# A change to a kernel

A Trainium2 kernel in raw Bass. Each change is traced through the code before it is run; then its result is given, and at the end why.

## The inputs

From the reference program:

~~~python
kernel_name = 'mk_gnn_preln_d4_gnn_r32_3cae65'
~~~

The reference program's inputs, by name, type and shape:

~~~text
x: float32 [3125, 128]
src: int32 [50000]
dst: int32 [50000]
edge_attr_64: float32 [50000, 64]
edge_weight: float32 [50000]
L0_gnn_fc_w: float32 [128, 128]
L0_gnn_fc_b: float32 [128]
L0_gnn_conv_w: float32 [2, 128, 128]
L0_gnn_conv_b: float32 [2, 128]
L0_gnn_bn_gamma: float32 [3, 128]
L0_gnn_bn_beta: float32 [3, 128]
L1_gnn_W_node: float32 [128, 128]
L1_gnn_W_edge: float32 [128, 64]
L1_gnn_a: float32 [4, 96]
L2_gnn_Wq: float32 [128, 128]
L2_gnn_bq: float32 [128]
L2_gnn_Wk: float32 [128, 128]
L2_gnn_bk: float32 [128]
L2_gnn_Wv: float32 [128, 128]
L2_gnn_bv: float32 [128]
L2_gnn_Wo: float32 [128, 128]
L2_gnn_bo: float32 [128]
L3_gnn_Wt: float32 [2, 128, 128]
L3_gnn_bt: float32 [2, 128]
L3_gnn_Wg: float32 [2, 128]
L3_gnn_bg: float32 [2]
~~~

## The kernel

This version passes the check below. Parts that the changes do not touch are left out, as marked.

~~~python
import concourse.bass as bass
from concourse import mybir
from contextlib import ExitStack
F32 = mybir.dt.float32
BF16 = mybir.dt.bfloat16
I32 = mybir.dt.int32
U32 = mybir.dt.uint32
U8 = mybir.dt.uint8
ALU = mybir.AluOpType
ACT = mybir.ActivationFunctionType
AX = mybir.AxisListType.X
P = 128
D = 128
# ... lines 14 to 16 left out
NP = NB * P
# ... lines 18 to 25 left out
TILES = (E // P + NB + 15) // 16 * 16
G = 8
FIRSTS = 640
PACK = 8
PAIRS = TILES // (2 * G)
ITEMS = FIRSTS + TILES
PACKS = ITEMS // PACK
CHUNK_T = TILES // 4
GROUPS = TILES // G
SLOTS = 2 * G + 1
RING = 4
ITERS = GROUPS // RING
# ... lines 38 to 42 left out
PACKS_A_GROUP = 3
# ... lines 44 to 47 left out
C_FIELDS, C_PICKS = 4, 8
# ... lines 49 to 53 left out
PASSES = ["sum", "sum", "part", "part", "block", "block"]
# ... lines 55 to 59 left out
def groups_before(k, kinds):
    return sum(GROUPS for q in PASSES[:k] if q in kinds)
def deep_rows(k, g):
    return 16 * G * (sum((GROUPS - 1 - g % DEEP) // DEEP + 1 for q in range(1, k)) + 1)
def bite_loads(m):
    return row_loads(4, -4) + 32 * (m // (2 * 4) + 1)
def parts_before(k):
    return groups_before(min(k, 4), ("sum",)) + (PACKS + 1) * max(k - 4, 0)
def row_loads(k, g):
    return 16 * (GROUPS // 4 * sum(1 for q in PASSES[:k] if q == "part") + g // 4 + 1)
# ... lines 70 to 78 left out
def eights(eng, peeled):
    for g in range(LONG * peeled):
        yield g, g % LONG, g // LONG
    with eng.Fori(peeled, GROUPS // LONG, 1) as i:
        for u in range(LONG):
            yield LONG * i + u, u, i
    for g in range(GROUPS // LONG * LONG, GROUPS):
        yield g, g % LONG, g // LONG
def long_loads(slot, i):
    return 16 * G * (i + 1)
def bites(k):
    firsts = FIRSTS // PACK
    order = []
    for q in range(GROUPS):
        order += list(range(firsts * q // GROUPS, firsts * (q + 1) // GROUPS)) + [firsts + q]
    return enumerate(order, PACKS * (k - 4))
def packs(g, u, i):
    if not isinstance(g, int):
        return [(PACKS_A_GROUP * (LONG * i + u - FIRST_PACK) + r, r) for r in range(PACKS_A_GROUP)]
    return [(PACKS_A_GROUP * (g - FIRST_PACK) + r, r) for r in range(PACKS_A_GROUP if g >= FIRST_PACK else 0)]
# ... lines 99 to 109 left out
def pair_there(p):
    return not isinstance(p, int) or 0 <= p < PAIRS
def there(g, before=GROUPS):
    return not isinstance(g, int) or 0 <= g < before
def gnn_kernel(nc, x, src, dst, edge_attr, edge_weight, fc_w, fc_b, conv_w, conv_b, bn_gamma, bn_beta,
               W_node, W_edge, a_vec, Wq, bq, Wk, bk, Wv, bv, Wo, bo, Wt, bt, Wg, bg, out):
    ctx = ExitStack()
    with ctx:
# ... lines 118 to 123 left out
        dst_dram = nc.dram_tensor("dst_dram", (GROUPS, G * P), BF16).ap()
        tab_dram = [nc.dram_tensor(f"tab{k}_dram", (N, WIDTH[k]), F32).ap() for k in range(4)]
        items_dram = nc.dram_tensor("items_dram", (P, ITEMS * P), U8).ap()
# ... lines 127 to 140 left out
        FT = pool2[:, 13104 - NP:13104]
        arena = sb("arena", [P, 3 * NB * D + NB * 8 + 2 * TILES * H])
        big = arena[:, 0:3 * NB * D + NB * 8]
        ZT = big[:, 0:NP]
        HT = big[:, NP:2 * NP]
        TAB = big[:, 2 * NP:2 * NP + NB * AW].rearrange("p (b f) -> p b f", b=NB)
        QKV = big[:, 0:3 * NP].rearrange("p (b f) -> p b f", b=NB)
# ... lines 148 to 178 left out
        S = arena[:, 3 * NB * D + NB * 8:3 * NB * D + NB * 8 + TILES * H]
# ... lines 180 to 185 left out
        e_dst = FT[0:LANES, 0:COLS].bitcast(I32)
        e_src = FT[0:LANES, COLS:2 * COLS].bitcast(I32)
        e_w = FT[0:LANES, 2 * COLS:3 * COLS]
        e_int = FT[0:LANES, 3 * COLS:4 * COLS].bitcast(I32)
# ... lines 190 to 205 left out
        idx_u = ZT[:, NP - TILES:NP].bitcast(U32)
# ... lines 207 to 211 left out
        sortw = big[:, 2 * NP:2 * NP + 3 * G * P].bitcast(BF16).rearrange("p (u a t n) -> p u a t n", u=3, a=2, n=P)
        dgb, signs, permb = sortw[:, 0], sortw[:, 1], sortw[:, 2]
        rec3 = [FT[:, NP - TILES * REC // 2:NP].bitcast(BF16), ZT[:, 0:TILES * REC // 2].bitcast(BF16),
# ... lines 215 to 228 left out
        dcol = FT[:, 0:TILES]
        dT = FT[:, 512:1024]
        dTb = FT[:, 1024:1280].bitcast(BF16).rearrange("p (c e) -> p c e", e=P)
        spread = FT[:, 1280:1280 + P * H]
        dT4 = dT.rearrange("p (c e) -> p c e", e=P)
        steps_ = FT[:, 2304:2816].rearrange("p (c e) -> p c e", e=P)
# ... lines 235 to 251 left out
        iotab = fwd[:, P // 2:P].bitcast(BF16)
        onesw = full[:, 0:P // 2].bitcast(BF16)
        COUNTED = G * (P + NB)
        counts = [pool2[0:LANES, COUNTED // 2 * i:COUNTED // 2 * (i + 1)].bitcast(BF16) for i in range(12)]
        counts += [big[0:LANES, COUNTED // 2 * i:COUNTED // 2 * (i + 1)].bitcast(BF16) for i in range(8)]
        ohlo = [c[:, 0:G * P].rearrange("p (t n) -> p t n", n=P) for c in counts]
        ohhi = [c[:, G * P:COUNTED].rearrange("p (t n) -> p t n", n=NB) for c in counts]
        ohd = pool2[0:LANES, 0:COLS * KEYS // 2].bitcast(BF16).rearrange("p (c k) -> p c k", k=KEYS)
        ohs = big[0:LANES, 0:COLS * KEYS // 2].bitcast(BF16).rearrange("p (c k) -> p c k", k=KEYS)
        RUN = COLS // 4
        HS0 = COLS * KEYS // 2
        upto = pool2[:, HS0:HS0 + NB * RUN].rearrange("p (s g) -> p s g", g=RUN)
        resets = big[:, HS0:HS0 + NB * RUN].rearrange("p (s g) -> p s g", g=RUN)
        LOOK0 = HS0 + NB * RUN
        ohdF = [pool2[:, LOOK0 + 4 * LANES * i:LOOK0 + 4 * LANES * (i + 1)] for i in range(2)]
        e_key = ACC[0:LANES, 6 * COLS:7 * COLS]
        SMALL0 = 13104 - NP + 4 * COLS
        later = pool2[0:LANES, SMALL0:SMALL0 + 500].bitcast(BF16).rearrange("p (a e) -> p a e", e=LANES)
        picked = pool2[0:LANES, SMALL0 + 500:SMALL0 + 500 + BATCH * NB].rearrange("p (t s) -> p t s", s=NB)
        behind = pool2[0:LANES, SMALL0 + 900:SMALL0 + 900 + BATCH]
        looked = pool2[0:LANES, SMALL0 + 916:SMALL0 + 916 + BATCH]
        counted = [big[:, LOOK0 + 400 * i:LOOK0 + 400 * (i + 1)].rearrange("p (q j s) -> p q j s", q=4, j=4) for i in range(2)]
        quarter = pool2[:, SMALL0 + 1508:SMALL0 + 1512]
        identb = pool2[:, SMALL0 + 932:SMALL0 + 932 + P // 2].bitcast(BF16)
        same_key = pool2[:, SMALL0 + 996:SMALL0 + 996 + P]
        same_before = pool2[:, SMALL0 + 1124:SMALL0 + 1124 + P]
        key_before = pool2[:, SMALL0 + 1252:SMALL0 + 1252 + P]
        key_i = pool2[:, SMALL0 + 1380:SMALL0 + 1380 + P].bitcast(I32)
        within_tile = pool2[:, 0:7 * TILES // 2].bitcast(BF16).rearrange("p (i t) -> p i t", i=7)
        begun = pool2[:, 7 * TILES // 2:14 * TILES // 2].bitcast(BF16).rearrange("p (i t) -> p i t", i=7)
        tile_start = pool2[:, 7 * TILES:8 * TILES]
        first_tile = pool2[0:NB, 7344:7344 + NB]
        first_behind = pool2[0:NB, 7370:7383].bitcast(BF16)[:, 0:NB]
        pad_tile = pool2[0:1, 7384:7384 + FIRSTS - NB * NB]
        pad_behind = pool2[0:1, 7400:7408].bitcast(BF16)[:, 0:FIRSTS - NB * NB]
        later_block = pool2[0:1, 7408:7408 + TILES].bitcast(I32)
        bucket4 = pool2[:, SMALL0:SMALL0 + 4 * 28].rearrange("p (a s) -> p a s", a=4)
        span = pool2[:, SMALL0 + 112:SMALL0 + 162].rearrange("p (a s) -> p a s", a=2)
        span_i = pool2[:, SMALL0 + 162:SMALL0 + 187].bitcast(I32)
        full_ = pool2[:, SMALL0 + 262:SMALL0 + 287]
        none_ = pool2[:, SMALL0 + 287:SMALL0 + 287 + NB]
        quart = pool2[:, SMALL0 + 320:SMALL0 + 348].rearrange("p (a i) -> p a i", a=4)
        weigh2 = pool2[:, SMALL0 + 348:SMALL0 + 356].bitcast(BF16)[:, 0:14].rearrange("p (i a) -> p i a", a=2)
        chosen = ZT[:, 0:4 * FIRSTS // 2].bitcast(BF16).rearrange("p (c w) -> p c w", c=4)
        tile_of = ZT[:, 2048:2048 + FIRSTS]
        turned_fields = ZT[:, 2048:2048 + 6 * P].bitcast(BF16).rearrange("p (c a e) -> p c a e", c=4, a=3)
        fields = MT[:, 1216:1216 + 3 * TILES // 2].bitcast(BF16).rearrange("p (a t) -> p a t", a=3)
        field_i = MT[:, 1216 + 3 * TILES // 2:1216 + 5 * TILES // 2].bitcast(I32)
# ... lines 300 to 306 stand in the diff
        rest = big[:, NP:2 * NP]
        tail = arena[:, 3 * NB * D + NB * 8:3 * NB * D + NB * 8 + NP]
        where = MT[0:1, 0:2 * TILES].bitcast(I32)
        def high(ap):
            halves = ap.bitcast(BF16)
            (step, count) = halves.ap[-1]
            return bass.AP(halves.tensor, halves.offset + 1, [*halves.ap[:-1], [2 * step, count // 2]])
        newblk = sb("newblk", [P, 2, SLOTS * H + 1])
        psum = ctx.enter_context(nc.psum_tensor("psum", [P, 4096], F32))
        bank = [psum[:, 512 * i:512 * (i + 1)] for i in range(8)]
        rows8 = [rows[:, i] for i in range(RING)]
        rows8 += [ACC[:, G * D * i:G * D * (i + 1)].rearrange("p (t f) -> p t f", t=G) for i in range(3)]
        rows8 += [pool2[:, 2 * RING * G * D:(2 * RING + 1) * G * D].rearrange("p (t f) -> p t f", t=G)]
        OH8 = [OH[:, i] for i in range(RING)]
        OH8 += [arena[:, 3 * NB * D + NB * 8 + G * P * i:3 * NB * D + NB * 8 + G * P * (i + 1)].rearrange("p (t n) -> p t n", t=G) for i in range(RING)]
        s_iota = sem("s_iota")
        s_load_x = sem("s_load_x")
        s_load_a = sem("s_load_a")
        s_load_w = sem("s_load_w")
        s_load_e = sem("s_load_e")
        s_consts = sem("s_consts")
        s_abd0 = sem("s_abd0")
        s_tot = sem("s_tot")
        s_keys = sem("s_keys")
        s_both = sem("s_both")
        s_upto = sem("s_upto")
        s_base = sem("s_base")
        s_ohT = sem("s_ohT")
        s_ohTc = sem("s_ohTc")
        s_pairs = sem("s_pairs")
        s_later = sem("s_later")
        s_look = sem("s_look")
        s_picked = sem("s_picked")
        s_recz = sem("s_recz")
        s_resets = sem("s_resets")
        s_recf = sem("s_recf")
        s_pre = sem("s_pre")
        s_masked = sem("s_masked")
        s_placed = sem("s_placed")
        s_recbase = sem("s_recbase")
        s_recinit = sem("s_recinit")
        s_recdef = sem("s_recdef")
        s_uemm = sem("s_uemm")
        s_ue = sem("s_ue")
        s_ea = [sem(f"s_ea{i}") for i in range(2)]
        s_eaT = sem("s_eaT")
        s_eaTc = sem("s_eaTc")
        s_es = sem("s_es")
# ... lines 355 to 374 left out
        s_made = sem("s_made")
        s_zt = sem("s_zt")
# ... lines 377 to 403 left out
        s_itemp = sem("s_itemp")
        s_itemc = sem("s_itemc")
        s_kept_items = [sem(f"s_kept_items{i}") for i in range(PACKS_A_GROUP)]
# ... lines 407 to 485 left out
        def flow(*lanes):
            for slot in range(CHUNKS + max(lag for lag, _ in lanes)):
                for lag, work in lanes:
                    if 0 <= slot - lag < CHUNKS:
                        work(*T_CH[slot - lag])
# ... lines 491 to 493 left out
        def _(sp):
# ... lines 495 to 500 left out
            for part in range(3):
                for h in range(4):
                    sp.dma_start(abd[32 * h:32 * h + 32, 4 * part + h:4 * part + h + 1],
                                 a_vec[h, 32 * part:32 * part + 32].rearrange("(p o) -> p o", o=1)).then_inc(s_load_a, 16)
# ... lines 505 to 544 left out
            for k in range(1, 4):
# ... lines 546 to 551 left out
                if k == 1:
# ... lines 553 to 559 left out
                    for b in range(PACKS):
                        sp.wait_ge(s_itemc, C_PICKS + 2 * (b + 1))
                        sp.dma_start(items_dram[:, PACK * P * b:PACK * P * (b + 1)], packed[b % PACKS_A_GROUP]).then_inc(s_kept_items[b % PACKS_A_GROUP], 16)
                if k in HEADS:
                    n0 = groups_before(k, ("part",))
                    for g in range(GROUPS):
# ... lines 566 to 569 left out
            for b in range(PACKS_A_GROUP):
                sp.wait_ge(s_kept_items[b], 16 * ((PACKS - 1 - b) // PACKS_A_GROUP + 1))
            sp.wait_ge(s_turned, CHUNKS * TURNED[5] + 1)
            sp.dma_start(where, where_dram).then_inc(s_itemrow, 16)
            for k in (4, 5):
                for m, b in bites(k):
                    if m >= LONG:
                        sp.wait_ge(s_cast, m + 1 - LONG)
                    sp.dma_start(bite8[m % LONG], items_dram[:, PACK * P * b:PACK * P * (b + 1)]).then_inc(s_bite[m // 2 % 4], 16)
# ... lines 579 to 585 left out
        def _(pool):
# ... lines 587 to 606 left out
            for k in range(4):
# ... lines 608 to 610 left out
                for g in range(GROUPS):
                    if k == 0 and g == EARLY // G:
                        pool.wait_ge(s_idx, 2)
                    if k in HEADS:
                        to, landed = wide[k][:, g % DEEP], s_slot[g % DEEP]
                        if g >= DEEP:
                            pool.wait_ge(s_msg, groups_before(k, ("part",)) + g - DEEP + 1)
# ... lines 618 to 630 left out
        def _(act):
# ... lines 632 to 640 left out
            def positive(c, n):
                act.wait_ge(s_nodes, c + 1)
                f = FT[:, c * 512:c * 512 + n * P]
# ... lines 644 to 651 left out
            def turned(stage, func=ACT.Copy):
                def work(c, n):
                    g = before(stage, c, TURNED)
                    act.wait_ge(s_turned, g + 1)
                    nc.scalar.activation(FT[:, c * 512:c * 512 + n * P], bank[g % 2][:, 0:n * P], func).then_inc(s_ft, 1)
# ... lines 657 to 724 left out
            def sort_records():
# ... lines 726 to 730 left out
                for i in steps(act, PAIRS):
                    for half in range(2):
                        g = 2 * i + half
                        act.wait_ge(s_keyb, g + 1)
                        if not isinstance(i, int):
# ... lines 736 to 742 left out
                        if there(g - 1):
                            keep(g - 1, 1 - half)
                keep(GROUPS - 1, 1)
                act.wait_ge(s_perm, GROUPS)
                act.sem_inc(s_recs, 1)
            def item_tables():
                for c in range(4):
# ... lines 750 to 752 left out
                    nc.scalar.activation(turned_fields[0:CHUNK_T, c].rearrange("p a e -> p (a e)"), bank[7][0:CHUNK_T, 0:3 * P], ACT.Copy).then_inc(s_itemc, 1)
                for w in range(2):
                    for e in range(2):
                        act.wait_ge(s_itemp, P_FIELDS + 2 * w + e + 1)
                        lo, hi = 512 * w, min(512 * (w + 1), FIRSTS)
                        nc.scalar.activation(ends[e][:, lo:hi], bank[7][:, 0:hi - lo], ACT.Copy).then_inc(s_itemc, 1)
            def item_counts():
                def keep(b, slot, i, peeled):
                    for part in range(2):
                        act.wait_ge(s_itemp, P_PICKS + 2 * b + part + 1)
                        if part == 0 and not peeled:
                            act.wait_ge(s_kept_items[slot], 16 * i)
                        nc.scalar.activation(packed[slot][:, 512 * part:512 * (part + 1)], bank[7][:, :], ACT.Copy).then_inc(s_itemc, 1)
                act.wait_ge(s_dst, 32)
                for b in range(PACKS_A_GROUP):
                    keep(b, b, 0, True)
                with act.Fori(1, PACKS // PACKS_A_GROUP, 1) as i:
                    for u in range(PACKS_A_GROUP):
                        keep(PACKS_A_GROUP * i + u, u, i, False)
                for b in range(PACKS // PACKS_A_GROUP * PACKS_A_GROUP, PACKS):
                    keep(b, b % PACKS_A_GROUP, b // PACKS_A_GROUP, False)
# ... lines 774 to 780 left out
            def part_pass(k):
                n0 = groups_before(k, ("part",))
# ... lines 783 to 785 left out
                def transposed(g, half, slot, loads):
                    act.wait_ge(s_dstb[slot], loads)
                    if n0 or there(g - 2):
# ... lines 789 to 791 left out
                    nc.scalar.activation(o, dstb[:, slot, :, :].rearrange("p t n -> p (t n)"), ACT.Square,
# ... lines 793 to 795 left out
                def run_edges(p, which):
                    if p0 or there(p - 2):
                        act.wait_ge(s_full, p0 + p - 1)
                    nc.scalar.activation(rst2[:, which, :], etab[:, bass.ds(p, 1), :].rearrange("p a e -> p (a e)"), ACT.Copy).then_inc(s_rst, 1)
                def block_edges(p, which):
                    if p0 or there(p - 2):
# ... lines 802 to 804 left out
                def onehots(g, half):
                    if n0 or there(g - 2):
# ... lines 807 to 815 left out
                def exponents(p):
                    act.wait_ge(s_lm, p0 + p + 1)
                    if p0 or there(p - 1):
# ... lines 819 to 822 left out
                    for half in range(2):
                        if n0 or there(p - 1):
# ... lines 825 to 831 left out
                def leave(p, which, half):
                    act.wait_ge(s_osum, n0 + 2 * p + half + 1)
                    if p0 or there(p - 2):
# ... lines 835 to 840 left out
                def factors(p, which):
                    act.wait_ge(s_farg, p0 + p + 1)
                    if p0 or there(p - 1):
# ... lines 844 to 898 left out
            for layer in range(3):
                if layer == 0:
                    root()
                    flow((0, turned(0, ACT.Relu)), (1, only(0, root)), (1, made(0, cols[:, 0:1])))
                else:
                    if layer == 2:
                        item_tables()
                        item_counts()
                    flow((0, made(layer, cols[:, layer:layer + 1])))
                answer(bnv[:, 3:4], bnv[:, 2:3], ACT.Sqrt)
                act.wait_ge(s_bnv, layer + 1)
                for c, n in T_CH:
                    to = HT if layer == 0 else FT
                    nc.scalar.activation(to[:, c * 512:c * 512 + n * P], ZT[:, c * 512:c * 512 + n * P], ACT.Relu,
                                         scale=bnv[:, 5:6], bias=bnv[:, 6:7]).then_inc(s_relu, 1)
                if layer == 0:
# ... lines 915 to 928 left out
        def _(pe):
# ... lines 930 to 942 left out
            def make(stage, w):
                def work(c, n):
# ... lines 945 to 953 left out
                    nc.tensor.matmul(made_bank(stage, c)[:, 0:n * P], w, FT[:, c * 512:c * 512 + n * P], start=True, stop=True).then_inc(s_made, 1)
# ... lines 955 to 994 left out
            def spread_degrees(which):
                if which:
                    pe.wait_ge(s_sums, 3 * groups_before(len(PASSES), ("part",)))
# ... lines 998 to 1006 left out
            def products(c, n):
                pe.wait_ge(s_ft, before(4, c, TURNED) + 1)
                for h in range(0, n, 2):
# ... lines 1010 to 1012 left out
                    for q in range(min(2, n - h)):
                        b = 4 * c + h + q
                        last = nc.tensor.matmul(bank[4 + r % 4][:, 2 * D * q:2 * D * (q + 1)], FT[:, b * P:(b + 1) * P],
                                                wT[:, 2:4, :].rearrange("p a f -> p (a f)"), start=True, stop=True)
                    last.then_inc(s_qkv, 1)
            def queries():
                pe.wait_ge(s_kv, 2 * CHUNKS - 1)
                for c, n in T_CH:
                    if c >= 4:
                        pe.wait_ge(s_q, c - 3)
                    for q in range(n):
                        b = 4 * c + q
                        last = nc.tensor.matmul(bank[4 + c % 4][:, q * D:(q + 1) * D], FT[:, b * P:(b + 1) * P], wT[:, 1, :], start=True, stop=True)
# ... lines 1026 to 1076 left out
            def edge_transposes(g, half, buf):
                if there(g - 2):
# ... lines 1079 to 1083 left out
            def edge_products(g, half):
                pe.wait_ge(s_eaTc, g + 1)
                if there(g - 2):
# ... lines 1087 to 1119 left out
            for i in rounds(pe, COLS // G // 10):
                for r in range(5):
                    for step in range(4):
                        buf, kind = 4 * r + step, step % 2
                        pe.wait_ge(s_hoh, 2 * (20 * i + buf + 1))
                        for j in range(G):
                            first = isinstance(i, int) and i == 0 and buf < 2 and j == 0
                            final = isinstance(i, int) and i > 0 and buf >= 18 and j == G - 1
# ... lines 1128 to 1130 left out
            def sort_keys(g, half):
                pe.wait_ge(s_dg, g + 1)
                if there(g - 1):
# ... lines 1134 to 1140 left out
            def sort_products(g, half):
                pe.wait_ge(s_rk, g + 1)
                if there(g - 1):
                    pe.wait_ge(s_perm, g)
                for j in range(G):
                    for part in range(3):
                        last = nc.tensor.matmul(bank[2][:, REC * j:REC * (j + 1)], permb[:, half, j, :],
                                                rec3[part][:, bass.ds(REC * (G * g + j), REC)], start=(part == 0), stop=(part == 2))
# ... lines 1149 to 1173 left out
            def sum_pass(k):
                if k in IN_PSUM:
                    return long_pass(k)
                for i in steps(pe, ITERS):
                    for q in range(RING):
                        g = RING * i + q
                        pe.wait_ge(s_ohw, G * (g + 1))
                        if there(g - 2):
# ... lines 1182 to 1185 left out
                                                    rows[:, q, j, :], OH[:, q, j, :], start=True, stop=True)
                        last.then_inc(s_part, 1)
                        sort_keys(g, q % 2)
                        if there(g - 1):
                            sort_products(g - 1, 1 - q % 2)
                sort_products(GROUPS - 1, 1)
            def turn_fields(c):
                pe.wait_ge(s_itemv, V_FIELDS)
                if c:
                    pe.wait_ge(s_itemc, c)
                else:
                    pe.wait_ge(s_etab, (PAIRS + 3) // 4)
                for a in range(3):
                    last = nc.tensor.matmul(bank[7][0:CHUNK_T, P * a:P * (1 + a)], fields[:, a, CHUNK_T * c:CHUNK_T * (c + 1)], identw,
                                            start=True, stop=True)
                last.then_inc(s_itemp, 1)
            def pick_ends(w):
                pe.wait_ge(s_itemv, V_TILES)
                pe.wait_ge(s_itemrow, ROWS_THERE + 32)
                lo, hi = 512 * w, min(512 * (w + 1), FIRSTS)
                for e in range(2):
                    pe.wait_ge(s_itemc, C_FIELDS + 2 * w + e)
                    for c in range(4):
                        for a in ((0, 1) if e == 0 else (2,)):
                            last = nc.tensor.matmul(bank[7][:, 0:hi - lo], turned_fields[0:CHUNK_T, c, a, :], chosen[0:CHUNK_T, c, lo:hi],
                                                    start=(c == 0 and a != 1), stop=(e == 1 and c == 3))
                    if e == 0:
                        last = nc.tensor.matmul(bank[7][:, 0:hi - lo], onesw[0:1, :], behind_row[:, lo:hi], start=False, stop=True)
                    last.then_inc(s_itemp, 1)
            def pack_items(b, slot, part):
                if part == 0:
                    pe.wait_ge(s_itemv, V_TILES + 2 * b + 2)
                pe.wait_ge(s_itemc, C_PICKS + 2 * b + part)
                for j in range(4):
                    lo, hi = P * (4 * part + j), P * (4 * part + j + 1)
                    last = nc.tensor.matmul(bank[7][:, P * j:P * (j + 1)], onehots[slot][0][:, lo:hi], onehots[slot][1][:, lo:hi],
                                            start=True, stop=True)
                last.then_inc(s_itemp, 1)
            def clear_sums(k):
                pe.wait_ge(s_free, {1: 1, 4: 2, 5: 3}[k])
                for c, n in T_CH:
                    nc.tensor.matmul(bank[c][:, 0:n * P], zero[0:1, 0:P], zero[0:1, 0:n * P], start=True, stop=False)
            def close_sums():
                for c, _ in T_CH:
                    last = nc.tensor.matmul(bank[c][:, 0:1], zero[0:1, 0:P], zero[0:1, 0:1], start=False, stop=True)
                return last
            def long_pass(k):
                edge_columns()
# ... lines 1234 to 1242 stand in the diff
                        rounds_ = max(len(between), 1)
                        for j in range(G * r // rounds_, G * (r + 1) // rounds_):
                            last = nc.tensor.matmul(psum[:, bass.ds(vals[j] * P, P)], rows8[slot][:, j, :], OH8[slot][:, j, :],
                                                    start=False, stop=False)
                    if isinstance(g, int) and g == GROUPS - 1:
                        last = close_sums()
                    last.then_inc(s_part, 1)
                    if isinstance(g, int) and g < LONG:
                        if g == 0:
                            edge_lasts()
                        elif g <= (PAIRS + 7) // 8:
                            for c in range(2 * g - 2, min(2 * g, (PAIRS + 3) // 4)):
                                edge_steps(c)
                        elif g == 5:
                            for c in range(4):
                                turn_fields(c)
                        elif g == 6:
                            pick_ends(0)
                            pick_ends(1)
            def turn_sums(c, n):
                pe.wait_ge(s_weighted, before(7, c, SUMS) + 1)
                if c >= 2:
                    pe.wait_ge(s_nodes, c - 1)
                for q in range(n):
                    last = nc.tensor.transpose(bank[(7, 0)[c % 2]][:, q * P:(q + 1) * P], acc3[:, 4 * c + q, 0:D], ident[:, :])
                last.then_inc(s_itemp, 1)
            def item_regs(q, half):
                _, vals = nc.values_load_multi_w_load_instructions(
                    where[0:1, G * (2 * q + half):G * (2 * q + half + 1)], engines=[pe.engine], min_val=0, max_val=NB - 1,
                    skip_runtime_bounds_check_because="the table holds block numbers of at most NB - 1")
                return vals
            def q_of(b):
                return next(q for q in range(GROUPS) if b < FIRSTS // PACK * (q + 1) // GROUPS)
            def block_pass(k):
                table = big[:, 2 * NP:2 * NP + NB * AW]
                firsts = FIRSTS // PACK
                clear_sums(k)
                pe.wait_ge(s_itemrow, ROWS_THERE + 48)
                pe.wait_ge(s_table, CHUNKS * k)
                ahead = []
                for m, b in bites(k):
                    vals = ahead if b >= firsts else None
                    pe.wait_ge(s_cast, m + 1)
                    for j in range(PACK):
                        if not vals and j == 4 and b == firsts * q_of(b) // GROUPS:
                            ahead.append(item_regs(q_of(b), 0))
                        item, w = (bite32 if vals else bite16)[m % HELD][:, P * j:P * (j + 1)], PACK * b + j
                        if vals:
                            last = nc.tensor.matmul(psum[:, bass.ds(vals[1][j] * P, P)], item, table[:, bass.ds(vals[0][j] * AW, D)],
                                                    start=False, stop=False)
                        elif j == 0 or w < NB * NB:
                            d, of = min(w, NB * NB - 1) // NB, min(w, NB * NB - 1) % NB
                            for part in (table[:, of * AW:of * AW + D], rest[:, of * D:(of + 1) * D], tail[:, of * D:(of + 1) * D]):
                                last = nc.tensor.matmul(psum[:, d * P:(d + 1) * P], item, high(part), start=False, stop=False)
                    last.then_inc(s_part, 1)
                    if vals:
                        ahead = []
                    elif b + 1 == firsts * (q_of(b) + 1) // GROUPS:
                        ahead.append(item_regs(q_of(b), 1))
                close_sums().then_inc(s_part, 1)
            def part_pass(k):
                n0 = groups_before(k, ("part",))
                p0 = n0 // 2
                ww = WW[k]
                def fetch(g, half):
                    vals = block_regs(g)
                    pe.wait_ge(s_oht, n0 + g + 1)
                    if n0 or there(g - 2):
                        pe.wait_ge(s_prod, n0 + g - 1)
# ... lines 1312 to 1319 left out
                def turn_scores(p, sl):
                    pe.wait_ge(s_sg, n0 + 2 * p + 2)
                    if p0 or there(p - 1):
                        pe.wait_ge(s_lm, p0 + p)
                        pe.wait_ge(s_msg, n0 + 2 * p)
                    if p0 or there(p - 2):
# ... lines 1326 to 1330 left out
                def part_sums(g, half):
# ... lines 1332 to 1334 left out
                    if n0 or there(g - 1):
# ... lines 1336 to 1368 left out
            for layer in range(3):
                if layer == 0:
                    flow((0, turn(0)), (1, make(0, wfc[:, 0, :])))
                else:
                    flow((0, make(layer, wfc[:, layer, :])))
                flow((0, back(layer)))
                if layer == 0:
                    degree_rows()
                    spread_degrees(0)
                if layer < 2:
                    sum_pass(layer)
            flow((0, turn(3)), (1, make(3, wT[:, 0, :])), (1, side(3, FT, ust[:, :], 8)), (2, back(3)))
# ... lines 1381 to 1392 left out
        def _(dve):
# ... lines 1394 to 1566 left out
            for i in rounds(dve, COLS // G // 10):
                for r in range(5):
                    if there(i - 1):
# ... lines 1570 to 1582 left out
            ask()
            link(v.reciprocal(stat[:, 0, :], stat[:, 3, :]))
            link(v.tensor_scalar(stat[:, 1, :], hist[:, 0, :], 0.0, None, ALU.is_gt))
            link(v.tensor_tensor(dinv_in[:, :], stat[:, 0, :], stat[:, 1, :], ALU.mult))
            link(v.tensor_scalar(stat[:, 2, :], hist[:, 1, :], 1.0, None, ALU.max))
            ask()
            link(v.reciprocal(dinv_out[:, :], stat[:, 3, :]))
            dve.sem_inc(s_dinv, 1)
            def per_node(s):
                return s.unsqueeze(2).to_broadcast([P, NB, D])
            ft3 = FT[:, :].rearrange("p (b f) -> p b f", b=NB)
            def norm_stats(c, n, half=HALF):
                for b in range(4 * c, 4 * c + n):
                    queued(v.bn_stats(lnst[:, b, :], X[:, b, :]))
                dve.wait_ge(s_dve, done[0])
                for b in range(4 * c, 4 * c + n):
                    queued(v.bn_aggr(meanvar[:, b, :], lnst[:, b, :]))
                if c + 1 == half:
                    norm_ask(0, 4 * half)
                elif c + 1 == CHUNKS:
                    norm_ask(4 * half, NB)
                if c == half:
                    norm_answer(0, 4 * half)
                elif c + 1 == CHUNKS:
                    norm_answer(4 * half, NB)
            def norm_ask(lo, hi):
                dve.wait_ge(s_dve, done[0])
                link(v.tensor_scalar(stat[:, 2, lo:hi], meanvar[:, lo:hi, 1], EPS, None, ALU.add))
                dve.sem_inc(s_sq_in, 1)
                asked[0] += 1
            def norm_answer(lo, hi):
                dve.wait_ge(s_sq_out, asked[0])
                link(v.reciprocal(stat[:, 4, lo:hi], stat[:, 3, lo:hi]))
                for b in range(lo, hi):
                    v.tensor_scalar(HN[:, b, :], X[:, b, :], meanvar[:, b, 0:1], stat[:, 4, b:b + 1], ALU.subtract, ALU.mult).then_inc(s_normed, 1)
            def chunk_of(t, c, n):
                return t[:, 4 * c:4 * c + n, :]
            def turned_back(stage, c, n):
                g = before(stage, c, MADE)
                dve.wait_ge(s_back, g + 1)
                return back_bank(stage, c)[:, 0:n * P].rearrange("p (b f) -> p b f", b=n)
            def add_to_x(stage):
                def work(c, n):
                    of = turned_back(stage, c, n)
                    v.tensor_tensor(chunk_of(X, c, n), chunk_of(X, c, n), of, ALU.add).then_inc(s_taken, 1)
                    dve.wait_ge(s_taken, before(stage, c, MADE) + 1)
                    norm_stats(c, n)
                return work
# ... lines 1631 to 1636 stand in the diff
            def sorted_rows():
                dve.wait_ge(s_recs, 1)
                link(v.tensor_copy(idx_s[:, :], recS[:, :, R_SRC]))
                dve.sem_inc(s_idx, 1)
            def table_by_degree(stage):
                def work(c, n):
                    of = turned_back(stage, c, n)
                    v.tensor_tensor(TAB[:, 4 * c:4 * c + n, 0:D], of, dinv_in[:, 4 * c:4 * c + n].unsqueeze(2).to_broadcast([P, n, D]),
                                    ALU.mult).then_inc(s_taken, 1)
                    dve.wait_ge(s_taken, before(stage, c, MADE) + 1)
                    dve.sem_inc(s_table, 1)
                return work
            def residual(layer):
                def work(c, n):
                    dve.wait_ge(s_relu, CHUNKS * layer + c + 1)
                    h = HT[:, c * 512:c * 512 + n * P]
                    v.tensor_tensor(h, h, FT[:, c * 512:c * 512 + n * P], ALU.add).then_inc(s_hadd, 1)
                return work
            def head_table(c, n):
                of = turned_back(3, c, n)
                g = before(3, c, SIDE)
                v.tensor_copy(TAB[:, 4 * c:4 * c + n, 0:D], of).then_inc(s_taken, 1)
                dve.wait_ge(s_side, g + 1)
                scores = bank[2 + g % 2][:, 0:8 * n].rearrange("p (b f) -> p b f", b=n)
                queued(v.tensor_copy(chunk_of(at4, c, n), scores[:, :, 4:8]))
                v.tensor_copy(TAB[:, 4 * c:4 * c + n, D:D + 4], scores[:, :, 0:4]).then_inc(s_side_read, 1)
                dve.wait_ge(s_taken, before(3, c, MADE) + 1)
                dve.wait_ge(s_side_read, g + 1)
                dve.wait_ge(s_dve, done[0])
                dve.sem_inc(s_table, 1)
            def gated_table(stage):
                def work(c, n):
                    of = turned_back(stage, c, n)
                    g = before(stage, c, SIDE)
                    if stage == 7:
                        v.tensor_copy(chunk_of(HN, c, n), of).then_inc(s_gate_in, 1)
                    dve.wait_ge(s_side_read, g + 1)
                    v.tensor_tensor(stat[:, 7, 4 * c:4 * c + n], stat[:, 6, 4 * c:4 * c + n], dinv_out[:, 4 * c:4 * c + n], ALU.mult).then_inc(s_gate_out, 1)
                    dve.wait_ge(s_gate_out, g - CHUNKS + 1)
                    if stage == 7:
                        dve.wait_ge(s_gate_in, c + 1)
                    v.tensor_tensor(TAB[:, 4 * c:4 * c + n, 0:D], of, stat[:, 7, 4 * c:4 * c + n].unsqueeze(2).to_broadcast([P, n, D]),
                                    ALU.mult).then_inc(s_taken, 1)
                    dve.wait_ge(s_taken, before(stage, c, MADE) + 1)
                    whole = TAB[:, 4 * c:4 * c + n, 0:D]
                    link(v.tensor_tensor(feature_chunk(rest, c, n), whole, high(whole), ALU.subtract))
                    link(v.tensor_tensor(feature_chunk(tail, c, n), feature_chunk(rest, c, n), high(feature_chunk(rest, c, n)), ALU.subtract))
                    dve.sem_inc(s_table, 1)
# ... lines 1685 to 1708 left out
            def diagonals(g, half):
                if there(g - 2):
# ... lines 1711 to 1713 left out
            def permutations(g, half):
                dve.wait_ge(s_sign, G * (g + 1))
                if there(g - 2):
# ... lines 1717 to 1754 left out
                link(v.tensor_scalar(fields[:, 1, :], fields[:, 1, :], float(P), None, ALU.mult))
                link(v.tensor_copy(fields[:, 2, :], recS[:, :, R_DST]))
                dve.sem_inc(s_itemv, 1)
            def item_tiles():
                link(v.tensor_tensor(ends[0][:, FIRSTS:ITEMS], recS[:, :, R_SRC], later_behind[:, :], ALU.add))
                link(v.tensor_copy(ends[1][:, FIRSTS:ITEMS], recS[:, :, R_DST]))
                dve.wait_ge(s_itemrow, ROWS_THERE + 32)
                for c in range(4):
                    v.tensor_scalar(chosen[0:CHUNK_T, c, :], tile_of[0:CHUNK_T, :], -float(CHUNK_T * c), lane[0:CHUNK_T, 0:1],
                                    ALU.add, ALU.is_equal).then_inc(s_itemv, 1)
            def item_onehots(b, slot):
                dve.wait_ge(s_itemp, P_PICKS + 2 * (b - 3) + 2)
                for e in range(2):
                    for j in range(PACK):
                        last_ = v.tensor_scalar(onehots[slot][e][:, P * j:P * (j + 1)], iotab, ends[e][:, bass.ds(PACK * b + j, 1)], None, ALU.is_equal)
                    last_.then_inc(s_itemv, 1)
            def long_pass(k):
                parts = groups_before(k, ("sum",))
                def prepare(g, slot):
                    if there(g - LONG):
                        dve.wait_ge(s_part, parts + g - LONG + 1)
                    for j in range(G):
                        one = recS[:, bass.ds(G * g + j, 1), :].rearrange("p t r -> p (t r)")
                        v.tensor_scalar(OH8[slot][:, j, :], iota[:, 0:P], one[:, R_DST:R_DST + 1], one[:, R_W:R_W + 1],
                                        ALU.is_equal, ALU.mult).then_inc(s_ohw, 1)
                dve.wait_ge(s_dve, done[0])
                dve.sem_inc(s_free, 1)
                for g, slot, i in eights(dve, 2):
                    early = isinstance(g, int) and g < FIRST_PACK
                    if early:
                        prepare(g, slot)
                        if g == 0:
                            edge_start()
                        elif g == 1:
                            edge_columns()
                        elif g == 2:
                            edge_lasts()
                            item_fields()
                            item_tiles()
                        elif 3 <= g < 3 + (PAIRS + 7) // 8:
                            for c in range(2 * g - 6, min(2 * g - 4, (PAIRS + 3) // 4)):
                                edge_steps(c)
                        elif g == FIRST_PACK - 1:
                            prepare(g + 1, (slot + 1) % LONG)
                            dve.wait_ge(s_itemc, C_PICKS)
                    elif there(g + 1):
                        prepare(g + 1, (slot + 1) % LONG)
                    for b, at in packs(g, slot, i):
# ... lines 1803 to 1810 stand in the diff
                dve.wait_ge(s_dve, done[0])
                dve.sem_inc(s_free, 1)
                for m, b in bites(k):
                    dve.wait_ge(s_bite[m // 2 % 4], bite_loads(m))
                    if m >= HELD:
                        dve.wait_ge(s_part, parts + m - PACKS * (k - 4) - HELD + (1 if m - PACKS * (k - 4) >= HELD else 0))
                    v.tensor_copy((bite16 if b < FIRSTS // PACK else bite32)[m % HELD], bite8[m % LONG]).then_inc(s_cast, 1)
                dve.wait_ge(s_part, parts + PACKS + 1)
            def sum_pass(k, weighted):
                if k in IN_PSUM:
                    return long_pass(k)
                def prepare(g, q):
                    if there(g - RING):
                        dve.wait_ge(s_part, g - RING + 1)
                    for j in range(G):
                        one = recU[:, bass.ds(G * g + j, 1), :].rearrange("p t r -> p (t r)")
                        v.tensor_scalar(OH[:, q % RING, j, :], iota_p, one[:, R_DST:R_DST + 1], one[:, R_W:R_W + 1],
                                        ALU.is_equal, ALU.mult).then_inc(s_ohw, 1)
                dve.wait_ge(s_recf, 16)
                link(v.tensor_copy(idx_u[:, 0:EARLY], recU[:, 0:EARLY, R_SRC]))
                dve.sem_inc(s_idx, 1)
                dve.wait_ge(s_recl, 16)
                link(v.tensor_copy(idx_u[:, EARLY:TILES], recU[:, EARLY:TILES, R_SRC]))
                dve.sem_inc(s_idx, 1)
                queued(v.tensor_copy(iota_p, iota[:, 0:P]))
                queued(v.tensor_copy(iota2_p, iota2))
                queued(v.tensor_copy(ident_p, ident[:, :]))
                link(v.memset(ACC[:, :], 0.0))
                prepare(0, 0)
                link(v.tensor_scalar(key[:, :], recU[:, :, R_DST], float(P), lane[:, 0:1], ALU.mult, ALU.add))
                split(rec3, S[:, :], MT[:, 0:TILES * REC])
                dve.wait_ge(s_stored[0], 16 * CHUNKS)
                diagonals(0, 0)
                for i in rounds(dve, ITERS):
                    for q in range(RING):
                        g = RING * i + q
                        vals = block_regs(g)
                        if there(g + 1):
                            prepare(g + 1, q + 1)
                            diagonals(g + 1, 1 - q % 2)
                        if there(g - 1):
                            permutations(g - 1, 1 - q % 2)
                        dve.sem_clear(s_add)
                        dve.wait_ge(s_part, g + 1)
                        for j in range(G):
                            acc = ACC[:, bass.ds(vals[j] * AW, D)]
                            if j:
                                dve.wait_ge(s_add, j)
                            elif there(g - 1):
# ... lines 1860 to 1862 left out
                permutations(GROUPS - 1, 1)
                dve.wait_ge(s_acc, GROUPS)
            def part_pass(k):
                n0 = groups_before(k, ("part",))
# ... lines 1867 to 1870 left out
                def score_rows(p, i, u, half):
                    g = 2 * p + half
                    slot = 2 * u + half
                    dve.wait_ge(s_got, n0 + g + 1)
                    if half == 0 and (p0 or there(p - 2)):
                        dve.wait_ge(s_sub, p0 + p - 1)
                    dve.wait_ge(s_slot[slot], deep_rows(k, slot) + 16 * G * i)
# ... lines 1878 to 1909 left out
                def runs_backward(p, which):
                    n = p0 + p
                    dve.wait_ge(s_runs, n + 1)
                    if p0 or there(p - 1):
# ... lines 1914 to 1916 left out
                def below_maximum(p, sl):
                    n = p0 + p
                    dve.wait_ge(s_runTT, n + 1)
                    if p0 or there(p - 1):
# ... lines 1921 to 1928 left out
                def weigh(p, half, slot):
                    g = 2 * p + half
                    dve.wait_ge(s_ex, p0 + p + 1)
                    if n0 or there(g - 2):
                        dve.wait_ge(s_osum, n0 + g - 1)
                    part = wide[k][:, slot, :, 0:D] if k == 2 else wide[k][:, slot, :, D:2 * D]
                    ex = bank[3][:, P + half * G * heads:P + (half + 1) * G * heads].rearrange("p (t h) -> p t h", h=heads)
                    v.tensor_tensor(heads_of(weighed[k][:, half, :, :], k)[:, :, :, 0:w], part.rearrange("p t (h d) -> p t h d", h=heads),
                                    ex.unsqueeze(3).to_broadcast([P, G, heads, w]), ALU.mult).then_inc(s_msg, 1)
                def reference_tops(p, which):
# ... lines 1939 to 1944 left out
                    if there(p - 1):
# ... lines 1946 to 1978 left out
                def rescale(p, which, first):
                    f = by_slot(bank[3][:, 2 * P:2 * P + SLOTS * heads])
                    own = sums[k][:, which, :, :]
                    if p0 or there(p - 1):
# ... lines 1983 to 2133 left out
            for layer in range(3):
                def channel_stats(c, n):
                    dve.wait_ge(s_zt, before(layer, c, MADE) + 1)
                    queued(v.bn_stats(bnst[:, c, :], ZT[:, c * 512:min(N, c * 512 + 512)]))
                if layer == 0:
                    flow((0, channel_stats))
                else:
                    dve.wait_ge(s_spreadc, CHUNKS)
                    flow((0, lambda c, n: weighted_nodes(layer, c, n)), (2, lambda c, n: sorted_rows() if layer == 1 and c == 2 else None), (3, channel_stats))
# ... lines 2143 to 2147 left out
                link(v.tensor_tensor(bnv[:, 5:6], bnv[:, 4:5], cols[:, 3 + layer:4 + layer], ALU.mult))
                link(v.tensor_tensor(bnv[:, 7:8], bnv[:, 0:1], bnv[:, 5:6], ALU.mult))
                link(v.tensor_tensor(bnv[:, 6:7], cols[:, 6 + layer:7 + layer], bnv[:, 7:8], ALU.subtract))
                dve.sem_inc(s_bnv, 1)
                if layer == 0:
                    flow((0, table_by_degree(0)))
                elif layer == 1:
# ... lines 2155 to 2157 left out
                if layer < 2:
                    sum_pass(layer, True)
# ... lines 2160 to 2193 left out
            def next_nodes(c, n):
                dve.wait_ge(s_itemp, P_PICKS + 2 * PACKS + c + 1)
                v.tensor_tensor(feature_chunk(FT, c, n), bank[(7, 0)[c % 2]][:, 0:n * P].rearrange("p (b f) -> p b f", b=n),
# ... lines 2197 to 2223 left out
~~~

## The check

Each version is built for the chip and then run in the instruction-level simulator with its race detector on. The run must end, and the outputs must be finite and agree with the reference within bounds. A version can fail by a data race, a semaphore race, a deadlock, NaN or inf, wrong values, a read of memory that it has not written, or a refusal by the build. The simulator fills memory that was never written with NaN and refuses most reads of bytes that still belong to an earlier tile. The race detector takes semaphore waits and drains, with what follows from them, as order. Queue order serves between TensorE's matmuls and transposes, except in the row-tile case below; on another engine it does not order a compute instruction's write after an earlier compute instruction's read, whatever the distance. It also counts as data races, when nothing orders them, two engines on one PSUM bank and 32-partition quadrant, reads included; two matmuls from different row tiles of one tiling mode into one bank and quadrant; and two Pool instructions in which different Q7 cores both read or both write the same 16 partitions, the cores being counted from each operand's start partition. A wait on an engine's compute instruction covers its earlier compute instructions. Most reads of SBUF or PSUM bytes last written under another tensor's name are refused, padding included.

## Change 1, to the kernel above

~~~diff
--- before.py
+++ after.py
@@ -300,7 +300,7 @@
         ends = [MT[:, 1216 + ITEMS * i:1216 + ITEMS * (i + 1)] for i in range(2)]
         behind_row = pool2[0:1, 9216:9216 + FIRSTS // 2].bitcast(BF16)
         onehots = [[ZT[:, PACK * P * b + PACK * P // 2 * e:PACK * P * b + PACK * P // 2 * (e + 1)].bitcast(BF16) for e in range(2)] for b in range(PACKS_A_GROUP)]
-        packed = [FT[:, PACK * P // 4 * b:PACK * P // 4 * (b + 1)].bitcast(U8) for b in range(PACKS_A_GROUP)]
+        packed = [FT[:, NP - PACK * P // 4 * (b + 1):NP - PACK * P // 4 * b].bitcast(U8) for b in range(PACKS_A_GROUP)]
         bite8 = [pool2[:, PACK * P // 4 * b:PACK * P // 4 * (b + 1)].bitcast(U8) for b in range(LONG)]
         bite32 = [pool2[:, 2048 + PACK * P * b:2048 + PACK * P * (b + 1)] for b in range(HELD)]
         bite16 = [b[:, 0:PACK * P // 2].bitcast(BF16) for b in bite32]
@@ -1234,9 +1234,13 @@
                 clear_sums(k)
                 for g, slot, i in eights(pe, 2):
                     vals = block_regs(g)
+                    between = [(b, at, part) for b, at in packs(g, slot, i) if there(b, PACKS) for part in range(2)]
+                    if isinstance(g, int) and g == GROUPS - 1:
+                        for b, at, part in between:
+                            pack_items(b, at, part)
+                        between = []
                     pe.wait_ge(s_ohw, G * (GROUPS + g + 1))
                     pe.wait_ge(s_slot[slot], long_loads(slot, i))
-                    between = [(b, at, part) for b, at in packs(g, slot, i) if there(b, PACKS) for part in range(2)]
                     for r, (b, at, part) in enumerate(between or [(None, None, None)]):
                         if between:
                             pack_items(b, at, part)
@@ -1631,6 +1635,9 @@
             def feature_chunk(t, c, n):
                 return t[:, c * 512:c * 512 + n * P].rearrange("p (b f) -> p b f", b=n)
             def weighted_nodes(layer, c, n):
+                if layer == 2 and 4 * P * (c + 1) > NP - PACKS_A_GROUP * PACK * P // 4:
+                    for b in range(PACKS_A_GROUP):
+                        dve.wait_ge(s_kept_items[b], 16 * ((PACKS - 1 - b) // PACKS_A_GROUP + 1))
                 if 4 * P * (c + 1) > NP - TILES * REC // 2:
                     dve.wait_ge(s_sorted, GROUPS)
                 v.tensor_tensor(feature_chunk(FT, c, n), sums_of(layer - 1, c, n), chunk_of(HN, c, n), ALU.mult).then_inc(s_weighted, 1)
@@ -1803,8 +1810,6 @@
                         if there(b, PACKS):
                             item_onehots(b, at)
                 dve.wait_ge(s_dst, 32)
-                for b in range(PACKS_A_GROUP):
-                    dve.wait_ge(s_kept_items[b], 16 * ((PACKS - 1 - b) // PACKS_A_GROUP + 1))
                 dve.wait_ge(s_part, parts + GROUPS)
             def block_pass(k):
                 parts = parts_before(k)
~~~

### Trace

1. The diff, hunk by hunk.
- `packed`: the three uint8 pack buffers move from FT columns 0:768 to the last 768 columns of FT, in reversed order.
- PE `long_pass`: `between` is built earlier. For g == GROUPS - 1 all packs are issued before the `s_ohw` and `s_slot` waits, and `between` is emptied. This touches bank 7, `s_itemv`, `s_itemc` and `s_itemp`.
- `weighted_nodes`: for layer 2, the late chunks wait on the three `s_kept_items` semaphores.
- DVE `long_pass`: those same three waits leave its end.

2. Sizes. `FIRSTS - NB*NB` and the 25-wide spans fit NB = 25, so NP = 3200 and CHUNKS = 7. TILES = 416 fits the printed loops: GROUPS 52, PAIRS 26, ITEMS 1056, PACKS 132. With three packs a group, FIRST_PACK = 8 makes group 51 carry packs 129, 130 and 131. TILES and FIRST_PACK are inferred, since their definitions are not fully printed.

3. Buffer slices. PACK*P//4 = 256 fp32 columns. Slot 0 is FT[2944:3200], slot 1 is 2688:2944, slot 2 is 2432:2688. Each is 1024 bytes as U8, matching two 512-element ACT writes and the `items_dram` slice of 1024. The slots are disjoint, and ACT and DMA both use the same list.

4. Does the new place hit live data? `steps_` is FT[2304:2816], overlapping slots 1 and 2. PE runs `edge_steps` at g = 1..4. `turn_fields(0)` at g = 5 waits `s_etab` >= (26+3)//4 = 7, after which come picks and packs. The first ACT write to `packed` waits `s_itemp` from pack 0, so it follows that wait. The bodies producing `s_etab` are left out; its final count stands for finished edge tables. `rec3[0]` also ends at NP, but its sort products belong to pass 0, and layer 1's late `weighted_nodes` already waits `s_sorted` >= GROUPS before overwriting it. `dTb` at 1024:1280 stays clear of the buffers, and the `s_dst` 32 waits remain on ACT and DVE.

5. Reuse of a slot. ACT writes packs 0, 1, 2 unguarded, then for i = 1..43 waits 16*i on `s_kept_items[slot]`. The middle trip i = 20 waits for 320, all DMAs of packs up to 57+u. The last trip i = 43 waits for 688. The increments on one slot never overlap, so each full multiple of 16 means landed data, as the Trainium skill's DMA page requires.

6. Does the threshold cover every chunk? The test is 512*(c+1) > 3200-768 = 2432. c = 3 gives 2048, false, and it writes FT[1536:2048]. c = 4 gives 2560, true, and it writes 2048:2560, which meets slot 2. c = 5 and 6 wait too. Each final count is 16*((131-b)//3+1) = 704 for b = 0, 1, 2, the full 44 DMAs. SP issues each DMA after `s_itemc`, so DVE's write follows the ACT write and the DMA read. The layer 2 relu into FT follows `s_bnv`, hence all chunks.

7. Last PE group. At g = 51, six `pack_items` calls run. Then `between or [(None, None, None)]` loops once with `rounds_` = 1, and j runs 0..7, so all eight sum matmuls are issued once. `close_sums` and `s_part` follow. In group 50 the old interleaving is kept, as it is for symbolic g.

8. Can the early packs deadlock? Pack 129 needs DVE one-hots `V_TILES + 260`. DVE prepared group 51 during g = 50, needing `s_part` only for group 43, then makes one-hots at g = 51 needing `s_itemp` of pack 126, issued by PE at g = 50. ACT needs pack DMAs from SP, which wait only on `s_itemc`. No cycle. The new DVE waits need ACT's `item_counts`, which precedes its layer 2 `made` flow and needs nothing from layer 2 chunks.

9. What else did the removed wait order? It made DVE follow ACT's final copy out of bank 7. Now `weighted_nodes(2, 0)` may run earlier and release PE's `make(2)`. If `made_bank(2, 0)` is bank 7 and nothing waits `s_itemc`, PE would write beside ACT's read. The bank choice and the waits of `make` before its matmul are left out, so no conflict is shown. The DVE reads of sums lie in banks 0..6, away from bank 7.

10. ZT. ACT's layer 2 `made` copies overwrite `onehots`. They wait for a later PE matmul, whose completion covers the pack matmuls, and PE had waited for the DVE one-hot writes. That stays ordered without the moved wait.

11. Weighing: the riskiest printed access is DVE's FT write at c = 4 over slot 2, closed by the added `dve.wait_ge(s_kept_items[b], ...)`. The bank 7 handover remains the open risk, as a race. The forecast is a pass with moderate confidence.

Verdict before the run: it passes the check (chance of passing: 64 in 100).

### Result

The version failed with a data race.

~~~text
PsumBankConflict: PSUM bank conflict (core 0): PE WRITE(psum) and the earlier Activation READ(psum) both use PSUM bank 7, partitions 0-31, and nothing orders them: the earlier instruction is Activation instruction #1003 and engine PE is only synchronized with Activation instructions through #1002.
Prior Instruction I-8525 : ACT Activation wait:S[s_itemp]>=R[Activation_tmp_8522] out=[dt.uint8@pool2_set+49856:[[52416, 128], [1, 512]]] in=[dt.float32@psum_set+3584:[[4096, 128], [1, 512]], 0, 1, 0] func=ActivationFunctionType.Copy  update:S[s_itemc]++1
Current Instruction I-18583 :  PE Matmult wait:S[s_zt]>=13 out=[dt.float32@psum_set+3584:[[4096, 128], [1, 512]]] in=[dt.float32@pool2_set+9904:[[13104, 128], [1, 512]], dt.float32@wfc_set+256:[[384, 128], [1, 128]]] start_tensor_calc=True stop_tensor_calc=True tile_size=(128, 128) tile_position=(0, 0)  update:S[s_made]++1
~~~

## Trying a fix

Step 9 found it: PE #I-18583, the layer 2 chunk 0 `make` (`wfc_set+256`, `s_zt` >= 13), overwrites bank 7 beside I-8525, ACT #1003, pack 131's second copy; PE knows only #1002. PE itself must wait for the final `s_itemc`, 8 + 2*132 = 272.

~~~diff
--- before.py
+++ after.py
@@ -1375,4 +1375,6 @@
                     flow((0, turn(0)), (1, make(0, wfc[:, 0, :])))
                 else:
+                    if layer == 2:
+                        pe.wait_ge(s_itemc, C_PICKS + 2 * PACKS)
                     flow((0, make(layer, wfc[:, layer, :])))
                 flow((0, back(layer)))
~~~

The wait orders every layer 2 PE write after ACT's last bank 7 copy. ACT reaches 272 before its layer 2 `made` flow, needing only packs PE has already issued and SP's pack DMAs, so no cycle appears. The early chunks keep the freedom the change gave DVE. The remaining risk is another order, in left-out lines, that the moved `s_kept_items` waits supplied; the printed accesses show none. Chance of passing: 86 in 100.

The patched version passed the check.

The pass confirms that the bank 7 order was missing and that the added wait closes it; the patched version was not run on a chip. The patch cures the fault and gives up the overlap of layer 2's first `make` with ACT's last pack copy.

"PE itself must wait" is too strong: a DVE wait for 272 before `weighted_nodes` would likely serve. "Needing only packs" omits `act.wait_ge(s_dst, 32)`. The early packs hunk was not tested alone.

## Why change 1 failed

The rule is in the Trainium skill's page on PSUM: TensorE and ScalarE meeting on one bank and quadrant raise `PSUM_COLLISION` and can spoil the read. A chip is harmed whenever the two overlap; how often they would was not run.

Before the change, the order ran from ACT's copies through SP's stores to DVE's `s_kept_items` waits, and so to whatever `weighted_nodes` released.

The trace in hindsight. Step 9 reached the right place, then left the question open because no conflict was shown. Step 11 named the handover as the open risk but still forecast a pass.

The body of `made_bank` and the waits of `make` before its matmul are indeed left out, but printed lines made bank 7 likely. `clear_sums` fills `bank[c]` for seven chunks, so bank 7 is the one bank that these sums never use.

The missing count could also be worked out. Step 8 followed the packs for deadlock but never set PE's last printed wait on `s_itemc`, `C_PICKS + 2 * b + part` = 8 + 262 + 1 = 271, beside the final value of `s_itemc`, 272. The last `pack_items` thus leaves one copy uncovered.

Step 6 is right that the threshold guards FT, but it checked only the SBUF duty of the moved waits; chunks 0 to 3 skip them. The counts in steps 5, 7 and 8 hold on recount.

To carry over. When a wait is moved or narrowed to the chunks that overlap one buffer, list every other resource it ordered indirectly, PSUM banks included, and check that each engine that next uses one still waits, directly or through another engine, for the count of the last conflicting access.
